# A change to a kernel

A Trainium2 kernel in Tile for eight cores. Each change is traced through the code before it is run; then its result is given, and at the end why.

## The inputs

From the reference program:

~~~python
kernel_name = 'mk_adj_preln_d4_adj_r2_e67ba2'
~~~

The reference program's inputs, by name, type and shape, before any split over the cores:

~~~text
x: bfloat16 [4096, 128]
adj: bfloat16 [4096, 4096]
L0_gnn_W1: bfloat16 [128, 256]
L0_gnn_b1: bfloat16 [256]
L0_gnn_W2: bfloat16 [256, 128]
L0_gnn_b2: bfloat16 [128]
L1_gnn_beta: bfloat16 [1]
L2_gnn_W: bfloat16 [2, 128, 64]
L2_gnn_a_self: bfloat16 [2, 64]
L2_gnn_a_neigh: bfloat16 [2, 64]
L2_gnn_bias: bfloat16 [128]
L3_gnn_W: bfloat16 [4, 128, 128]
L3_gnn_a_src: bfloat16 [4, 128]
L3_gnn_a_tgt: bfloat16 [4, 128]
~~~

## The kernel

This version passes the check below. Parts that the changes do not touch are left out, as marked.

~~~python
from contextlib import ExitStack
from concourse import mybir
import concourse.bass as bass
import concourse.kernels.custom_comms.mesh as mesh
F32 = mybir.dt.float32
BF = mybir.dt.bfloat16
F16 = mybir.dt.float16
A = mybir.AluOpType
AF = mybir.ActivationFunctionType
X = mybir.AxisListType.X
ET = mybir.EngineType
G = [list(range(8))]
STAGE = 4
THETA0 = 4.8828122e-4
NEG = 1e9
def input_shard_spec():
    s8 = ("core_a", "core_b", "hbm")
    return {"adj": (s8, None), "x": (s8, None)}
def kernel(tc, ins, outs):
    nc = tc.nc
    V, S, T, P = nc.vector, nc.scalar, nc.tensor, nc.gpsimd
    def gather(out, in_):
        mesh.tile_mesh_allgather_device(tc, out, in_, "R p f -> S p R f", replica_groups=G)
    class Fill:
        def __init__(self):
            self.q = []
        def __call__(self, n=1):
            for _ in range(min(n, len(self.q))):
                self.q.pop(0)()
    with ExitStack() as stk:
# ... lines 31 to 36 left out
        R0, R1, R2, R3, R4 = [big.tile([128, 16384], BF, name="R%d" % i) for i in range(5)]
        Lall = gp.tile([128, 8, 512], F16, name="Lall", tag="ga")
# ... lines 39 to 45 left out
        def load(eng, r):
            eng.dma_start(out=adjn[:, r], in_=adjd[:, :, r * 512:(r + 1) * 512])
        for r in range(3):
            load(nc.sync, r)
        W1b = R2[:, 0:256]
        W2b = R2[:, 256:512].rearrange("p (k d) -> p k d", k=2)
        b1 = lp.tile([1, 256], BF, name="b1")
        b2 = lp.tile([1, 128], BF, name="b2")
        beta = sb.tile([128, 1], F32, name="beta")
        bias2 = sb.tile([128, 128], F32, name="bias2")
        Wc2 = sb.tile([128, 2, 64], BF, name="Wc2")
        av2 = R2[:, 1024:1280].rearrange("p (k h d) -> p k h d", k=2, h=2)
        W3 = sb.tile([128, 4, 128], BF, name="W3")
        av3 = R2[:, 1280:2304].rearrange("p (k h d) -> p k h d", k=2, h=4)
        idf = sb.tile([128, 128], F32, name="idf")
# ... lines 61 to 63 left out
        P.dma_start(out=b1[:], in_=ins["L0_gnn_b1"].rearrange("(o f) -> o f", o=1))
        P.dma_start(out=b2[:], in_=ins["L0_gnn_b2"].rearrange("(o d) -> o d", o=1))
        P.dma_start(out=beta[:], in_=ins["L1_gnn_beta"][:].partition_broadcast(128))
        P.dma_start(out=bias2[:], in_=ins["L2_gnn_bias"][:].partition_broadcast(128))
        ones1 = sb.tile([128, 128], F32, name="ones1")
        V.memset(ones1[:], 1.0)
        epsln = sb.tile([128, 1], F32, name="epsln")
        V.memset(epsln[:], 1e-5)
        bad = sb.tile([128, 4], F32, name="bad")
        epsn = sb.tile([128, 1], F32, name="epsn")
        V.memset(epsn[:], 1e-7)
        idb = sb.tile([128, 128], BF, name="idb")
        id9 = sb.tile([128, 128], BF, name="id9")
        SEL = sb.tile([128, 512], BF, name="SEL")
        SPL = sb.tile([128, 4, 32], BF, name="SPL")
        RB = sb.tile([128, 2, 4, 32], BF, name="RB")
        wa2 = sb.tile([128, 4], F32, name="wa2")
        wa3 = sb.tile([128, 8], F32, name="wa3")
        junk = sb.tile([128, 128], F32, name="junk")
        junka = sb.tile([128, 128], F32, name="junka")
        Xr = sb.tile([128, 4, 128], F32, name="Xr")
        Q = sb.tile([128, 4, 128], F32, name="Q")
        rs = sb.tile([128, 4], F32, name="rs")
        def weights_dot(out, w, a):
            V.tensor_tensor_reduce(out=junk[:, 0:w.shape[-1]], in0=w, in1=a, scale=1.0, scalar=0.0,
                                   op0=A.mult, op1=A.add, accum_out=out)
        def small(name, shape=(128, 4)):
            return wk.tile(list(shape), F32, name=name)
        def dot4(out, in0, in1, scale):
            for b in range(4):
                V.tensor_tensor_reduce(out=junk[:], in0=in0(b), in1=in1(b), scale=scale, scalar=0.0,
                                       op0=A.mult, op1=A.add, accum_out=out[:, b:b + 1])
        def stats(src, parts=None):
            st, mv, lv = small("st", (128, 4, 6)), small("mv", (128, 4, 2)), small("lv")
            for b in range(4):
                if parts is None:
                    V.bn_stats(out=st[:, b, :], in_=src[:, b, :])
            for b in range(4):
                V.bn_aggr(out=mv[:, b, :], in_=st[:, b, :] if parts is None else parts[:, b])
            S.activation(out=lv[:], in_=mv[:, :, 1], func=AF.Ln, bias=epsln[:])
            S.activation(out=rs[:], in_=lv[:], func=AF.Exp, scale=-0.5)
            for b in range(4):
                V.tensor_scalar(out=Q[:, b, :], in0=src[:, b, :], scalar1=mv[:, b, 0:1], scalar2=0.0,
                                op0=A.subtract, op1=A.max)
        def sumsq_q(lo):
            ss = small("ssq")
            for b in range(2):
                S.activation(out=junka[:, lo:], in_=Q[:, b + 2, lo:], func=AF.Square, accum_out=ss[:, b + 2:b + 3])
            for b in range(2):
                V.tensor_tensor_reduce(out=junk[:, lo:], in0=Q[:, b, lo:], in1=Q[:, b, lo:], scale=1.0, scalar=0.0,
                                       op0=A.mult, op1=A.add, accum_out=ss[:, b:b + 1])
            return ss
        def split3(dst, src, shape):
            r = wk.tile(shape, F32, name="sp%d" % shape[1])
            V.tensor_copy(out=dst[0], in_=src)
            V.tensor_tensor(out=r[:], in0=src, in1=dst[0], op=A.subtract)
            V.tensor_copy(out=dst[1], in_=r[:])
            V.tensor_tensor(out=dst[2], in0=r[:], in1=dst[1], op=A.subtract)
        def tt(out, a, b, op):
            V.tensor_tensor(out=out[:], in0=a[:], in1=b[:], op=op)
        def log_gain(ss, name, between=None):
            lg, g = small(name + "l"), small(name)
            V.tensor_scalar(out=lg[:], in0=ss[:], scalar1=1e-14, scalar2=None, op0=A.max)
            S.activation(out=lg[:], in_=lg[:], func=AF.Ln)
            S.activation(out=g[:], in_=lg[:], func=AF.Exp, scale=-0.5)
            if between:
                between()
            V.tensor_scalar(out=g[:], in0=g[:], scalar1=THETA0, scalar2=1.0, op0=A.mult, op1=A.max)
            return g
        adjT = R1[:].rearrange("p (c i) -> p c i", i=512)
        EA = R2[:].rearrange("p (b r c q) -> p b r c q", b=4, r=8, c=4)
        mt = R4[:, 0:2048].rearrange("p (b j) -> p b j", b=4)
        amax = sb.tile([128, 4], BF, name="amax")
        T0 = sb.tile([128, 4], F32, name="T0")
        ps0 = l0.enter_context(tc.psum_pool(name="ps0", bufs=1))
        yps = [ps0.tile([128, 2, 128], F32, name="yps%d" % k) for k in range(2)]
# ... lines 140 to 142 left out
        def transposes(r):
            for c2 in (2 * r, 2 * r + 1):
                pt = pt0.tile([128, 2, 512], BF, name="pt", tag="pt")
                for k in range(2):
                    bj = (c2 * 2 + k) % 4
                    for b in range(4):
                        T.transpose(pt[:, k, b * 128:(b + 1) * 128],
                                    adjn[:, r, b, bj::4], idb[:])
                (S.copy if c2 % 2 == 0 or r < 2 else V.tensor_copy)(out=adjT[:, c2 * 2:c2 * 2 + 2, :], in_=pt[:])
        def rowmax(r):
            if r == 1:
                V.tensor_tensor(out=mt[:], in0=adjn[:, 0], in1=adjn[:, 1], op=A.max)
            elif r > 1:
                V.tensor_tensor(out=mt[:], in0=mt[:], in1=adjn[:, r], op=A.max)
        V.tensor_copy(out=idb[:], in_=idf[:])
        V.memset(SEL[:], 0.0)
        for t in (SPL, RB):
            P.memset(t[:], 0.0)
        P.memset(SPL[:, :, 6:13], 1.0)
        wp = pt0.tile([128, 512], F32, name="wp", tag="pt")
        for _ in range(5):
            T.matmul(wp[:], lhsT=idb[:], rhs=SEL[:], start=True, stop=True)
        stats(xb)
        ss = sumsq_q(1)
# ... lines 167 to 172 left out
        Lf = lp.tile([128, 4, 128], F32, name="Lf")
        L16 = lp.tile([128, 512], F16, name="L16")
# ... lines 175 to 181 left out
        hold = lp.tile([1, 4], F16, name="hold")
# ... lines 183 to 188 left out
        nc.sync.dma_start(out=W1b, in_=ins["L0_gnn_W1"][:, :])
        nc.sync.dma_start(out=W2b, in_=ins["L0_gnn_W2"].rearrange("(k f) d -> f k d", k=2))
        nc.sync.dma_start(out=Wc2[:], in_=ins["L2_gnn_W"].rearrange("h f d -> f h d"))
        nc.sync.dma_start(out=av2[:, 0], in_=ins["L2_gnn_a_self"].rearrange("h d -> (h d)").partition_broadcast(128))
# ... lines 193 to 196 left out
        def agg(r):
            for bj in range(4):
                c = r * 4 + bj
                for b in range(4):
                    T.matmul(y(b), lhsT=adjT[:, c, b * 128:(b + 1) * 128], rhs=Lall[:, r, bj * 128:(bj + 1) * 128],
                             start=(c == 0 and b % 2 == 0), stop=(c == 31 and b % 2 == 1), skip_group_check=True)
        def exp_adj(k, w=2):
            b, r = divmod(k, 8)
            S.activation(out=EA[:, b, r:r + w].rearrange("p r c q -> p r q c"),
                         in_=adjn[:, r:r + w, b, :].rearrange("p r (q c) -> p r q c", c=4), func=AF.Exp)
        fe = Fill()
        fe.q += [lambda k=k: exp_adj(2 * k) for k in (4, 8, 12, 5, 9, 13, 6, 10, 14, 7, 11, 15)]
        fe.q += [lambda k=k: exp_adj(k, 1) for k in range(8)]
        transposes(0)
        V.tensor_scalar(out=id9[:], in0=idf[:], scalar1=NEG, scalar2=None, op0=A.mult)
# ... lines 212 to 214 left out
        tt(LL, LL, ss0, A.mult)
        V.tensor_copy(out=Xr[:], in_=xb)
        for r in range(1, 3):
            transposes(r)
            rowmax(r)
        wp = pt0.tile([128, 512], F32, name="wp", tag="pt")
        for _ in range(6):
            T.matmul(wp[:], lhsT=idb[:], rhs=SEL[:], start=True, stop=True)
        for g in range(4):
            V.memset(SEL[32 * g:32 * g + 3, :], 1.0)
        for r in range(3, 8):
            for k in ((0, 1), (2,), (3,), (4,), (5,))[r - 3]:
                agg(k)
            transposes(r)
            rowmax(r)
            fe((0, 0, 1, 1, 0)[r - 3])
        agg(6)
        agg(7)
        lt.close()
        arow = sb.tile([128, 512], BF, name="arow")
        ps2 = l0.enter_context(tc.psum_pool(name="ps2", bufs=1))
        DT = adjT
        BT = R3[:].rearrange("p (c i) -> p c i", i=512)
        fv, fa, fm = Fill(), Fill(), Fill()
        order = [0, 2, 4, 6, 8, 10, 12, 14, 1, 3, 5, 7, 9, 11, 13, 15]
        def diff(q):
            sl = slice(q * 2, q * 2 + 2)
            V.tensor_tensor(out=DT[:, sl], in0=adjT[:, sl], in1=arow[:].unsqueeze(1).to_broadcast([128, 2, 512]),
                            op=A.subtract)
            if q in multiplied:
                fa.q.append(lambda: expd(q))
        def expd(q):
            sl = slice(q * 2, q * 2 + 2)
            S.activation(out=BT[:, sl], in_=DT[:, sl], func=AF.Exp, scale=NEG)
        multiplied = [order[n] for n in (1, 3, 5, 6, 8, 9, 11, 12, 14, 15)]
        for n in (1, 3, 5, 6, 8, 9, 0, 2, 4, 11, 7, 10, 12, 13, 14, 15):
            q = order[n]
            fv.q.append(lambda q=q: diff(q))
        def tree(*ws):
            for w in ws:
                V.tensor_tensor(out=mt[:, :, 0:w], in0=mt[:, :, 0:w], in1=mt[:, :, w:2 * w], op=A.max)
        def row_of_max():
            ap_ = ps2.tile([128, 512], F32, name="ap_", tag="ap")
            for b in range(4):
                T.matmul(ap_[:, b * 128:(b + 1) * 128], lhsT=amax[:, b:b + 1].to_broadcast([128, 128]), rhs=idb[:],
                         start=True, stop=True)
            S.copy(out=arow[:], in_=ap_[:])
        wps = ps2.tile([128, 512], F32, name="wps")
        def warm(n, wps=wps):
            for _ in range(n):
                T.matmul(wps[:], lhsT=idb[:], rhs=SEL[:], start=True, stop=True)
        def misc():
            V.tensor_scalar(out=T0[:], in0=amax[:], scalar1=-1.0, scalar2=1.0, op0=A.mult, op1=A.add)
            V.tensor_scalar(out=T0[:], in0=T0[:], scalar1=-1e9, scalar2=None, op0=A.mult)
            for h in range(2):
                V.memset(RB[:, h, :, 3 * h:3 * h + 3], 1.0)
                split3([RB[:, h, :, 9 + k] for k in range(3)], T0[:], [128, 4])
        def dots(k):
            for h in range(2):
                weights_dot(wa2[:, k * 2 + h:k * 2 + h + 1], Wc2[:, h, :], av2[:, k, h, :])
            for h in range(4):
                weights_dot(wa3[:, k * 4 + h:k * 4 + h + 1], W3[:, h, :], av3[:, k, h, :])
        fm.q += [misc] + [lambda k=k: dots(k) for k in range(2)]
        YY, YL = small("YY"), small("YL")
        warm(5)
        for b in range(4):
            S.activation(out=junka[:], in_=y(b), func=AF.Square, accum_out=YY[:, b:b + 1])
        dot4(YL, y, lambda b: Lf[:, b, :], 2.0)
        g2 = log_gain(YY, "g2", lambda: tree(256))
        ss3 = small("ss3")
        tt(ss3, g2, YY, A.mult)
        tt(ss3, ss3, YL, A.add)
        tt(ss3, ss3, g2, A.mult)
        tt(ss3, ss3, LL, A.add)
        V.tensor_scalar(out=ss3[:], in0=ss3[:], scalar1=1e-14, scalar2=None, op0=A.max)
        l3, rn3, n3, ep, em, f3 = [small(k) for k in ("l3", "rn3", "n3", "ep", "em", "f3")]
        S.activation(out=l3[:], in_=ss3[:], func=AF.Ln)
        S.activation(out=n3[:], in_=l3[:], func=AF.Exp, scale=0.5)
        S.activation(out=ep[:], in_=n3[:], func=AF.Exp)
        S.activation(out=em[:], in_=n3[:], func=AF.Exp, scale=-1.0)
        S.activation(out=rn3[:], in_=l3[:], func=AF.Exp, scale=-0.5)
        fe(1)
        Y = lp.tile([128, 4, 128], F32, name="Y")
        for b in range(4):
            V.scalar_tensor_tensor(out=Y[:, b, :], in0=y(b), scalar=g2[:, b:b + 1], in1=Lf[:, b, :],
                                   op0=A.mult, op1=A.add)
        tt(f3, ep, em, A.subtract)
        V.scalar_tensor_tensor(out=f3[:], in0=f3[:], scalar=0.5, in1=rn3[:], op0=A.mult, op1=A.mult)
        tt(ep, ep, em, A.add)
        for b in range(4):
            if b < 2:
                V.tensor_scalar(out=Y[:, b, :], in0=Y[:, b, :], scalar1=f3[:, b:b + 1], scalar2=None, op0=A.mult)
            else:
                S.activation(out=Y[:, b, :], in_=Y[:, b, :], func=AF.Copy, scale=f3[:, b:b + 1])
        V.tensor_scalar(out=Y[:, :, 0], in0=ep[:], scalar1=0.5, scalar2=None, op0=A.mult)
        fT = [lp.tile([128, 512], BF, name="fT%d" % k) for k in range(2)]
        t1 = [lp.tile([128, 2, 512], BF, name="t1%d" % k) for k in range(2)]
        with tc.psum_pool(name="ps1", bufs=1) as ps1:
            warm(12)
            op_ = ps1.tile([128, 512], F32, name="op_")
            w1p = [ps1.tile([128, 512], F32, name="w1p0"), None]
            for b in range(4):
                T.transpose(op_[:, b * 128:(b + 1) * 128], Y[:, b, :], idf[:])
            S.copy(out=fT[0][:], in_=op_[:])
            V.tensor_tensor(out=fT[1][:], in0=op_[:], in1=fT[0][:], op=A.subtract)
            tree(128, 64, 32)
            V.tensor_reduce(out=amax[:], in_=mt[:, :, 0:32], axis=X, op=A.max)
            row_of_max()
            fv(3)
            w1p[1] = ps2.tile([128, 512], F32, name="w1p1", tag="ap")
            tp = [ps1.tile([128, 2, 128], F32, name="tp%d" % k) for k in range(2)]
            for k in range(2):
                T.matmul(w1p[k][:], lhsT=b1[:, k * 128:(k + 1) * 128], rhs=SEL[0:1, :], start=True, stop=False)
            for b in range(4):
                T.matmul(tp[b // 2][:, b % 2, :], lhsT=SEL[0:1, 0:128], rhs=b2[:], start=(b % 2 == 0), stop=False,
                         skip_group_check=True)
            for p in range(2):
                for k in range(2):
                    T.matmul(w1p[k][:], lhsT=W1b[:, k * 128:(k + 1) * 128], rhs=fT[p][:], start=False, stop=(p == 1))
            for k in range(2):
                S.activation(out=t1[0][:, k, :], in_=w1p[k][:], func=AF.Relu)
                V.scalar_tensor_tensor(out=t1[1][:, k, :], in0=w1p[k][:], scalar=0.0, in1=t1[0][:, k, :],
                                       op0=A.max, op1=A.subtract)
            for k in range(2):
                for p in range(2):
                    for b in range(4):
                        T.matmul(tp[b // 2][:, b % 2, :], lhsT=t1[p][:, k, b * 128:(b + 1) * 128], rhs=W2b[:, k, :],
                                 start=False, stop=(k == 1 and p == 1), skip_group_check=True)
            fa(1)
            for k in range(2):
                V.tensor_tensor(out=Xr[:, 2 * k:2 * k + 2], in0=Xr[:, 2 * k:2 * k + 2], in1=tp[k][:], op=A.add)
        def finish(check=None, tail=None):
            ob = [sb.tile([128, 256], BF, name="ob%d" % k) for k in range(2)]
            oall = gp.tile([128, 2, 8, 256], BF, name="oall", tag="ga")
            def collect(tail=None):
                with tc.collective(replica_groups=G, shared_outs=[oall[:, 0], oall[:, 1]], sems=2) as cc:
                    incs = []
                    if tail:
                        tail(ob)
                    for k in range(2):
                        if not tail:
                            V.tensor_copy(out=ob[k][:], in_=Xr[:, 2 * k:2 * k + 2].rearrange("p b d -> p (b d)"))
                        incs.append(cc.remote_dma_broadcast_einops(oall[:, k], ob[k][:], remote_sem=cc.sems[k],
                                                                   repeat="R p f -> S p R f"))
                    for k in range(2):
                        cc.wait_inc(cc.sems[k], incs[k], acquire=[oall[:, k]])
                ov = outs[0].rearrange("(r p k b) d -> p r k (b d)", r=8, k=2, b=2)
                nc.sync.dma_start(out=ov[:, :, 0], in_=oall[:, 0])
                nc.scalar.dma_start(out=ov[:, :, 1], in_=oall[:, 1])
            collect(tail)
            if check:
                check(collect)
        X0 = ctx(tc.tile_pool(name="dram", bufs=1, space=bass.MemoryType.DRAM)).tile([128, 512], F32, name="X0")
        nc.sync.dma_start(out=X0[:], in_=Xr[:].rearrange("p b d -> p (b d)"))
        if STAGE == 1:
            fv(99)
            fm(9)
            fa(99)
            return finish()
        l0.close()
        l1 = ctx(ExitStack())
        lp = l1.enter_context(tc.sbuf_pool(name="l1", bufs=1))
        stats(Xr)
        ssn = sumsq_q(0)
        tt(r2_, rs, rs, A.mult)
# ... lines 380 to 382 left out
        S.activation(out=rnn[:], in_=rnn[:], func=AF.Exp, scale=-0.5)
        h1 = lp.tile([128, 4, 130], BF, name="h1")
        V.memset(h1[:, :, 128:130], 1.0)
        tt(rnn, rnn, rs, A.mult)
        xh = lp.tile([128, 4, 128], BF, name="xh")
        for b in range(2):
            V.tensor_scalar(out=xh[:, b, :], in0=Q[:, b, :], scalar1=rnn[:, b:b + 1], scalar2=None, op0=A.mult)
        for b in range(2, 4):
            S.activation(out=xh[:, b, :], in_=Q[:, b, :], func=AF.Copy, scale=rnn[:, b:b + 1])
        for b in range(4):
            S.activation(out=h1[:, b, 0:128], in_=Q[:, b, :], func=AF.Copy, scale=rs[:, b:b + 1])
        fa(2)
        xT = lp.tile([128, 512], BF, name="xT")
        xTb = lp.tile([128, 512], BF, name="xTb")
        betc = sb.tile([128, 1], F32, name="betc")
        with tc.psum_pool(name="ps3", bufs=1) as ps3:
            xp = ps3.tile([128, 512], BF, name="xp")
            wps = ps3.tile([128, 512], F32, name="wps1")
            warm(14, wps)
            for b in range(4):
                T.transpose(xp[:, b * 128:(b + 1) * 128], xh[:, b, :], idb[:])
            V.tensor_copy(out=xT[:], in_=xp[:])
            V.tensor_scalar(out=betc[:], in0=beta[:], scalar1=-20.0, scalar2=20.0, op0=A.max, op1=A.min)
            V.tensor_scalar(out=xTb[:], in0=xp[:], scalar1=betc[:], scalar2=None, op0=A.mult)
            warm(10, wps)
        xbuf = gp.tile([128, 2, 8, 256], BF, name="xbuf", tag="ga")
        hbuf = gp.tile([128, 2, 8, 260], BF, name="hbuf", tag="ga")
        xTa, h1a = [[t[:, k] for k in range(2)] for t in (xbuf, hbuf)]
        h1f = h1[:].rearrange("p b d -> p (b d)")
        with tc.collective(replica_groups=G, shared_outs=xTa + h1a, sems=4) as cc:
            incs = []
            for k, (o, i) in enumerate(((xTa[0], xT[:, 0:256]), (h1a[0], h1f[:, 0:260]),
                                        (xTa[1], xT[:, 256:512]), (h1a[1], h1f[:, 260:520]))):
                incs.append((cc.sems[k], cc.remote_dma_broadcast_einops(
                    o, i, remote_sem=cc.sems[k], repeat="R p f -> S p R f"), o))
            for sem, inc, o in incs:
                cc.wait_inc(sem, inc, acquire=[o])
        V.tensor_reduce(out=bad[:, 0:1], in_=ssn[:], axis=X, op=A.min)
        V.tensor_scalar(out=bad[:, 0:1], in0=bad[:, 0:1], scalar1=1e-2, scalar2=None, op0=A.is_lt)
        V.tensor_scalar(out=bad[:, 1:2], in0=beta[:], scalar1=beta[:], scalar2=400.0, op0=A.mult, op1=A.is_gt)
        for _ in range(3):
            fv(3)
            fa(1)
        fe(1)
        PT = R4[:].rearrange("p (c i) -> p c i", i=512)
        rec = small("rec")
        with tc.psum_pool(name="pc", bufs=3) as pc, tc.psum_pool(name="po", bufs=1) as po:
            o1 = [po.tile([128, 2, 130], F32, name="o1%d" % k) for k in range(2)]
            def cosine(n):
                c2 = order[n]
                r, e = divmod(c2, 2)
                cp = pc.tile([128, 2, 512], F32, name="cp")
                for k in range(2):
                    T.matmul(cp[:, k, :], lhsT=xTa[e][:, r, k * 128:(k + 1) * 128], rhs=xTb[:], start=True,
                             stop=c2 in multiplied)
                if c2 not in multiplied:
                    for k in range(2):
                        T.matmul(cp[:, k, :], lhsT=id9[:], rhs=DT[:, c2 * 2 + k, :], start=False, stop=True)
                sl = slice(c2 * 2, c2 * 2 + 2)
                S.activation(out=PT[:, sl], in_=cp[:], func=AF.Exp)
                if c2 in multiplied:
                    V.tensor_tensor(out=PT[:, sl], in0=PT[:, sl], in1=BT[:, sl], op=A.mult)
                fv(1)
                if n in (2, 3, 5, 7):
                    fa(1)
                if n in (7, 10, 13):
                    fm(1)
            def mix(n):
                c2 = order[n]
                r, e = divmod(c2, 2)
                for k in range(2):
                    for b in range(4):
                        T.matmul(o1[b // 2][:, b % 2, 0:129], lhsT=PT[:, c2 * 2 + k, b * 128:(b + 1) * 128],
                                 rhs=h1a[e][:, r, k * 130:k * 130 + 129], start=(n == 0 and k == 0 and b % 2 == 0),
                                 stop=(n == 15 and k == 1 and b % 2 == 1), skip_group_check=True)
# ... lines 458 to 465 left out
            for b in range(4):
                V.scalar_tensor_tensor(out=Xr[:, b, :], in0=o1[b // 2][:, b % 2, 0:128], scalar=rec[:, b:b + 1],
                                       in1=Xr[:, b, :], op0=A.mult, op1=A.add)
        if STAGE == 2:
            return finish()
        l1.close()
        l2 = ctx(ExitStack())
        lp = l2.enter_context(tc.sbuf_pool(name="l2", bufs=1))
        stats(Xr)
        HH = lp.tile([128, 4, 2, 66], BF, name="HH")
        LP = R4[:, 8192:9216].rearrange("p (r f) -> p r f", r=8)
        RAB = R4[:, 9216:10240].rearrange("p (h f) -> p h f", h=2)
        RCT = R4[:, 10240:11264].rearrange("p (h f) -> p h f", h=2)
# ... lines 479 to 481 left out
        nf = lp.tile([128, 32, 2], F32, name="nf")
        mu, r2 = [lp.tile([128, 2, 4], F32, name=k) for k in ("mu", "r2")]
        P.memset(RC4[:], 0.0)
        o2 = lp.tile([128, 4, 128], F32, name="o2")
        sn = lp.tile([128, 4, 4], F32, name="sn")
        hT = lp.tile([128, 512], F32, name="hT", tag="u")
        hTb, hb = [lp.tile([128, 512], BF, name=k) for k in ("hTb", "hb")]
        def row_side():
            split3([RB[:, :, :, 6 + k] for k in range(3)], sn[:, :, 0:2].rearrange("p b h -> p h b"), [128, 2, 4])
            V.tensor_copy(out=RB4[:], in_=RB[:].rearrange("p h b k -> p (h b) k").unsqueeze(2).to_broadcast(
                [128, 8, 4, 32]))
            V.tensor_scalar(out=RC4[:, :, :, 6:12], in0=RB4[:, :, :, 6:12], scalar1=-1.0, scalar2=None, op0=A.mult)
        with tc.psum_pool(name="ps4", bufs=1) as ps4:
            hp = [ps4.tile([128, 256], F32, name="hp%d" % k) for k in range(2)]
            wps = ps4.tile([128, 512], F32, name="wps4")
# ... lines 497 to 502 left out
            S.copy(out=hT[:, 256:512], in_=hp[1][:])
            fe(2)
            warm(2, wps)
            snp = ps4.tile([128, 4, 4], F32, name="snp")
# ... lines 507 to 513 left out
            hbp = ps4.tile([128, 512], BF, name="hbp")
# ... lines 515 to 517 left out
            hhp = ps4.tile([128, 4, 2, 64], F32, name="hhp")
            for b in range(4):
                T.matmul(hhp[:, b], lhsT=ones1[0:1, :], rhs=bias2[0:1, :], start=(b == 0), stop=False,
                         skip_group_check=True)
            for b in range(4):
                T.matmul(hhp[:, b], lhsT=hTb[:, b * 128:(b + 1) * 128], rhs=Wc2[:], start=False, stop=(b == 3),
                         skip_group_check=True)
            V.memset(HH[:, :, :, 64:66], 1.0)
# ... lines 526 to 528 left out
        HHa = gp.tile([128, 8, 528], BF, name="HHa", tag="ga")
        HHv = HHa[:].rearrange("p r (c h d) -> p r c h d", c=4, h=2)
        av = SPLa[:].rearrange("p r (c k) -> p (r c) k", c=4)[:, :, 0:6].rearrange("p c (h k) -> p c h k", k=3)
        M = R3[:].rearrange("p (c i) -> p c i", i=512)
        with tc.psum_pool(name="pt4", bufs=1) as pt4, tc.psum_pool(name="pz", bufs=3) as pz, \
# ... lines 534 to 536 left out
            lpp = pt4.tile([128, 8, 128], BF, name="lpp", tag="tp")
# ... lines 538 to 540 left out
            wz = pz.tile([128, 2, 512], F32, name="wz", tag="zp")
            warm(2, wz[:, 0])
            def chunk_max(eng, h, c):
                eng.tensor_scalar(out=M[:, c, :], in0=DT[:, c, :], scalar1=NEG, scalar2=nf[:, c, h:h + 1],
                                  op0=A.mult, op1=A.add)
            def fold(w, a, c):
                V.tensor_tensor(out=M[:, a:a + w], in0=M[:, a:a + w], in1=M[:, c:c + w], op=A.max)
            def chunk_max_pe(c2):
                mz = pz.tile([128, 2, 512], F32, name="mz", tag="zp")
                for k in range(2):
                    g, r = (c2 * 2 + k) % 4, c2 // 2
                    T.matmul(mz[:, k, :], lhsT=LP[32 * g:32 * g + 32, r, :], rhs=SEL[32 * g:32 * g + 32, :],
                             start=True, stop=False, tile_position=(32 * g, 0))
                for k in range(2):
                    T.matmul(mz[:, k, :], lhsT=id9[:], rhs=DT[:, c2 * 2 + k, :], start=False, stop=True)
                S.copy(out=M[:, c2 * 2:c2 * 2 + 2, :], in_=mz[:])
            def max_first():
# ... lines 558 to 571 left out
            def max_second():
                for c in range(16, 32):
                    chunk_max(P, 1, c)
                for c in (9, 10, 11, 0, 1, 2, 3):
                    chunk_max(V, 1, c)
                fold(4, 4, 8)
                for c in range(12, 16):
                    chunk_max(V, 1, c)
                for a, q in ((0, 3), (4, 4), (0, 5), (4, 6), (0, 7), (0, 1)):
                    fold(4, a, 4 * q)
                fold(2, 0, 2)
                fold(1, 0, 1)
            def row_side_t():
                rbp = pt4.tile([128, 2, 512], BF, name="rbp", tag="tp")
                for h in range(2):
                    for b in range(4):
                        T.transpose(rbp[:, h, b * 128:(b + 1) * 128], RB4[:, h * 4 + b].rearrange("p g k -> p (g k)"), idb[:])
                S.copy(out=RAB[:], in_=rbp[:])
            def max_tail_a(h):
                mp = pt4.tile([128, 4, 128], BF, name="mp", tag="tp")
# ... lines 592 to 602 left out
            def max_tail_b(h):
                rcp = pt4.tile([128, 512], BF, name="rcp", tag="tp")
                for b in range(4):
                    T.transpose(rcp[:, b * 128:(b + 1) * 128], RC4[:, h * 4 + b].rearrange("p g k -> p (g k)"), idb[:])
                V.tensor_copy(out=RCT[:, h, :], in_=rcp[:])
            zt = {}
            NDV = 6
            def scores_a(t):
                h, r = divmod(t, 8)
                zs = [pz.tile([128, 2, 512], F32, name="zp", tag="zp") for _ in range(2)]
# ... lines 613 to 616 left out
                def mask(n):
                    for q in range(n):
                        T.matmul(z(q), lhsT=id9[:], rhs=DT[:, r * 4 + q, :], start=(n == 4), stop=(n == 2))
                def side(R, start, stop):
                    for q in range(4):
                        T.matmul(z(q), lhsT=LP[32 * q:32 * q + 32, r, :], rhs=R[32 * q:32 * q + 32, h, :],
                                 start=start, stop=stop and q >= 2, tile_position=(32 * q, 0))
                if t < NDV:
                    mask(4)
                    side(RAB, False, False)
                else:
                    side(RAB, True, False)
                    side(RCT, False, True)
                    mask(2)
            def scores_c(t):
# ... lines 632 to 634 left out
                if t < NDV:
                    for q in range(4):
                        T.matmul(z(q), lhsT=LP[32 * q:32 * q + 32, r, :], rhs=RCT[32 * q:32 * q + 32, h, :],
                                 start=False, stop=True, tile_position=(32 * q, 0))
                else:
                    zm = R3[:, 8192 + t % 2 * 2048:10240 + t % 2 * 2048].bitcast(F32).rearrange("p (c i) -> p c i", c=2)
# ... lines 641 to 645 left out
            def context(t):
                h, r = divmod(t, 8)
                if r == 0:
                    oo[h] = po2.tile([128, 4, 66], F32, name="oo") if h == 0 else \
                        pt4.tile([128, 4, 66], F32, name="oo1", tag="tp")
                for q in range(4):
                    c = r * 4 + q
                    for b in range(4):
                        T.matmul(oo[h][:, b, 0:65], lhsT=PT[:, c % 16, b * 128:(b + 1) * 128], rhs=HHv[:, r, q, h, 0:65],
                                 start=(c == 0 and b == 0), stop=(c == 31 and b == 3), skip_group_check=True)
            oo = {}
            e2 = lp.tile([128, 4, 128], F32, name="e2", tag="u")
            def norm2(h, oo):
                hs = slice(h * 64, h * 64 + 64)
                V.reciprocal(out=r2[:, h, :], in_=oo[:, :, 64])
                V.tensor_tensor(out=o2[:, :, hs], in0=oo[:, :, 0:64],
                                in1=r2[:, h, :].unsqueeze(2).to_broadcast([128, 4, 64]), op=A.mult)
                V.tensor_scalar(out=e2[:, :, hs], in0=o2[:, :, hs], scalar1=0.0, scalar2=None, op0=A.min)
            st3 = lp.tile([128, 4, 2, 6], F32, name="st3")
            fd = Fill()
            def elu2(h):
                hs = slice(h * 64, h * 64 + 64)
                S.activation(out=e2[:, :, hs], in_=e2[:, :, hs], func=AF.Exp)
                V.scalar_tensor_tensor(out=o2[:, :, hs], in0=o2[:, :, hs], scalar=0.0, in1=Xr[:, :, hs],
                                       op0=A.max, op1=A.add)
                fd.q.append(lambda: V.tensor_tensor(out=Xr[:, :, hs], in0=e2[:, :, hs], in1=o2[:, :, hs], op=A.add))
                fd.q += [lambda b=b: V.bn_stats(out=st3[:, b, h, :], in_=Xr[:, b, hs]) for b in range(4)]
            max_first()
            row_side_t()
            scores_a(0)
            fe(5)
            wz = pz.tile([128, 2, 512], F32, name="wz", tag="zp")
            warm(5, wz[:, 0])
# ... lines 679 to 682 left out
            max_second()
            V.tensor_scalar(out=Xr[:], in0=Xr[:], scalar1=-1.0, scalar2=None, op0=A.add)
            scores_c(0)
            for t in range(16):
# ... lines 687 to 693 left out
                if t == 14:
                    wz = pz.tile([128, 2, 512], F32, name="wz", tag="zp")
# ... lines 696 to 705 left out
            elu2(1)
            fe(3)
            fd(9)
            stats(Xr, st3)
        if STAGE == 3:
            return finish()
# ... lines 712 to 716 left out
        FT = [R1[:, 0:8192], R1[:, 8192:16384], R4[:, 0:8192], R4[:, 8192:16384]]
        FT = [f.rearrange("p (c i) -> p c i", i=512) for f in FT]
        h3a = R3[:, 8192:12288].rearrange("p (r f) -> p r f", r=8)
        Gt = [R3[:, 12288 + 2048 * k:14336 + 2048 * k].rearrange("p (c d) -> p c d", d=128) for k in range(2)]
        hT3 = lp.tile([128, 512], F32, name="hT3", tag="acc")
        h3b = lp.tile([128, 512], BF, name="h3b")
        an = lp.tile([128, 4, 8], F32, name="an")
        am = lp.tile([32, 1], F32, name="am")
        agl = lp.tile([128, 18], F32, name="agl")
        agh = lp.tile([128, 8, 18], F32, name="agh")
        Ag = lp.tile([128, 4], F32, name="Ag")
        wA, u2, cn = [lp.tile([128, 4, 4], F32, name=k) for k in ("wA", "u2", "cn")]
        cr4 = lp.tile([4, 128], BF, name="cr4")
        g4 = lp.tile([4, 8, 128], BF, name="g4", tag="ok")
        cnb = lp.tile([128, 4, 4], BF, name="cnb")
        cbb = lp.tile([128, 4, 512], BF, name="cbb", tag="cbb")
        crows = {}
        def crow_gather(h):
            crows[h] = gp.tile([128, 8, 512], BF, name="crow", tag="ga")
            gather(crows[h][:], cbb[:, h, :])
        with tc.psum_pool(name="ps5", bufs=1) as ps5:
            hp = [ps5.tile([128, 256], F32, name="hp%d" % k) for k in range(2)]
            wps = ps5.tile([128, 512], F32, name="wps5")
# ... lines 740 to 747 left out
            warm(1, wps)
            fe(3)
            anp = ps5.tile([128, 4, 8], F32, name="anp")
            for b in range(4):
# ... lines 752 to 754 left out
            atp = ps5.tile([32, 128], F32, name="atp")
# ... lines 756 to 758 left out
            agp = ps5.tile([128, 4, 8], F32, name="agp")
# ... lines 760 to 762 left out
            gather(agh[:], agl[:])
            fe(2)
            V.tensor_reduce(out=Ag[:], in_=agh[:, :, 0:16].rearrange("p r (b h) -> p h r b", h=4), axis=mybir.AxisListType.XY,
                            op=A.max)
# ... lines 767 to 772 left out
            crp = ps5.tile([4, 128], BF, name="crp", tag="bp", bufs=2)
            T.transpose(crp[:], cnb[:, :, 0], idb[:])
            V.tensor_copy(out=cr4[:], in_=crp[:])
            def own_factors(h, bp):
                for b in range(4):
                    T.matmul(bp[:, b * 128:(b + 1) * 128], lhsT=cnb[:, b, h:h + 1].to_broadcast([128, 128]), rhs=idb[:],
                             start=True, stop=True)
                S.copy(out=cbb[:, h, :], in_=bp[:])
            warm(2, wps)
            own_factors(1, ps5.tile([128, 512], F32, name="bp", tag="bp", bufs=2))
            for h in range(2):
                crows[h] = gp.tile([128, 8, 512], BF, name="crow", tag="ga")
# ... lines 785 to 790 left out
        acc = lp.tile([128, 512], F32, name="acc")
        UT = lp.tile([128, 512], BF, name="UT")
        ve0 = lp.tile([128, 512], F32, name="ve0")
        lnq = lp.tile([128, 1], F32, name="lnq")
        V.memset(lnq[:], -1.3862943611198906)
        dl = lp.tile([128, 8, 16], F32, name="dl")
        rd = lp.tile([128, 8, 16], F32, name="rd")
# ... lines 798 to 802 left out
        def weights_max(s, b, lo=0, hi=2048):
            h, j0 = s // 2, (s % 2) * 2048
            cr = crows[h][:].rearrange("p r c -> p (r c)")
            V.tensor_scalar(out=Fn[s % 3][:, b, lo:hi], in0=cr[:, j0 + lo:j0 + hi], scalar1=wA[:, b, h:h + 1],
                            scalar2=u2[:, b, h:h + 1], op0=A.max, op1=A.mult)
        def weights_mul(s, b, lo=0, hi=2048, eng=None):
            f, j0 = Fn[s % 3][:, b, lo:hi], (s % 2) * 2048
            (eng or V).tensor_tensor(out=f, in0=f, in1=EAn[:, b, j0 + lo:j0 + hi], op=A.mult)
        def flip(s, c):
            fp = pf.tile([128, 512], BF, name="fp", tag="fp")
            for b in range(4):
                T.transpose(fp[:, b * 128:(b + 1) * 128], Fn[s % 3][:, b, c * 128:(c + 1) * 128], idb[:])
            return fp
        def unload(s, c, fp, dve):
            out, ac = FT[s % 4][:, c, :], dl[:, s, c:c + 1]
            if dve:
                V.tensor_scalar(out=out, in0=fp[:], scalar1=1.0, scalar2=0.0, op0=A.mult, op1=A.add, accum_out=ac)
            else:
                S.activation(out=out, in_=fp[:], func=AF.Copy, accum_out=ac)
        das = {}
        def den_send(s):
            das[s] = lp.tile([128, 8, 16], F32, name="da", tag="da", bufs=2)
            gather(das[s][:], dl[:, s, :])
        def den_recv(s):
            V.tensor_reduce(out=rd[:, s, :], in_=das[s][:].rearrange("p r c -> p c r"), axis=X, op=A.add)
            V.reciprocal(out=rd[:, s, :], in_=rd[:, s, :])
        def scale_pool(s):
            c0 = (s % 2) * 16
            for k in (0, 8):
                P.tensor_tensor(out=Gt[s % 2][:, k:k + 8], in0=h3v[:, c0 + k:c0 + k + 8, :],
                                in1=rd[:, s, k:k + 8].unsqueeze(2).to_broadcast([128, 8, 128]), op=A.mult)
        def scale_dve(s):
            c0 = (s % 2) * 16
            for c in range(16):
                V.tensor_scalar(out=Gt[s % 2][:, c, :], in0=h3v[:, c0 + c, :], scalar1=rd[:, s, c:c + 1], scalar2=None,
                                op0=A.mult)
        def sum_u(s, c):
            if s % 2 == 0 and c == 0:
                ups[s // 2] = pu.tile([128, 512], F32, name="up", tag="up", bufs=2)
            T.matmul(ups[s // 2][:], lhsT=Gt[s % 2][:, c, :], rhs=FT[s % 4][:, c, :],
                     start=(s % 2 == 0 and c == 0), stop=(s % 2 == 1 and c == 15))
        def vals_a(h):
            S.copy(out=UT[:], in_=ups[h][:])
        def vals_b(h):
            vst[h] = pu.tile([128, 512], F32, name="vp", tag="vp")
            for b in range(4):
                T.matmul(vst[h][:, b * 128:(b + 1) * 128], lhsT=idb[:], rhs=h3b[:, b * 128:(b + 1) * 128],
                         start=(b == 0), stop=False, skip_group_check=True)
            for b in range(4):
                T.matmul(vst[h][:, b * 128:(b + 1) * 128], lhsT=UT[:, b * 128:(b + 1) * 128], rhs=W3[:, h, :],
                         start=False, stop=True, skip_group_check=True)
        def vals_c(h):
            if h == 0:
                V.tensor_scalar(out=acc[:], in0=vst[h][:], scalar1=0.0, scalar2=None, op0=A.max)
            else:
                V.scalar_tensor_tensor(out=acc[:], in0=vst[h][:], scalar=0.0, in1=acc[:], op0=A.max, op1=A.add)
        ves = {}
        def vals_d(h):
            if h == 1:
                ve12 = lp.tile([128, 2, 512], F32, name="ve12", tag="cbb")
                ves[1], ves[2] = ve12[:, 0], ve12[:, 1]
            e = ve0[:] if h == 0 else ves[h]
            ves[h] = e
            S.activation(out=e, in_=vst[h][:], func=AF.Relu, scale=-1.0)
            S.activation(out=e, in_=e, func=AF.Exp, scale=-1.0)
        for r in range(8):
            rp = pu.tile([128, 512], F32, name="rp", tag="up", bufs=2)
# ... lines 870 to 873 left out
            if r == 3:
                fe(99)
        for lo, hi in ((0, 1024), (1024, 2048)):
            for b in (3, 0, 1, 2):
# ... lines 878 to 882 left out
        LAG = 10
        for s in range(8):
# ... lines 885 to 908 left out
            if s == 1:
                for h in (2, 3):
                    own_factors(h, pu.tile([128, 512], F32, name="bp", tag="vp"))
# ... lines 912 to 933 left out
        for c in range(16):
            sum_u(6, c)
        Xf = Xr[:].rearrange("p b d -> p (b d)")
        V.tensor_scalar(out=Xf, in0=Xf, scalar1=4.0, scalar2=-4.0, op0=A.mult, op1=A.add)
        for k in (acc[:], ves[0], ves[1]):
# ... lines 939 to 943 left out
        V.tensor_tensor(out=Xf, in0=Xf, in1=ves[2], op=A.add)
        V.tensor_reduce(out=bad[:, 0:1], in_=agh[:, :, 16:18], axis=mybir.AxisListType.XY, op=A.add)
        ok = lp.tile([128, 8, 16], F32, name="ok", tag="ok")
        V.tensor_scalar(out=ok[:], in0=rd[:], scalar1=1e-20, scalar2=None, op0=A.is_ge)
        V.scalar_tensor_tensor(out=ok[:], in0=rd[:], scalar=1e20, in1=ok[:], op0=A.is_le, op1=A.mult,
                               accum_out=bad[:, 1:2])
        V.scalar_tensor_tensor(out=bad[:, 2:3], in0=bad[:, 1:2], scalar=127.5, in1=bad[:, 0:1], op0=A.is_lt, op1=A.add)
        badp = pu.tile([1, 1], F32, name="badp", tag="up", bufs=2)
        T.matmul(badp[:], lhsT=bad[:, 2:3], rhs=ones1[:, 0:1], start=True, stop=True)
        flag = lp.tile([1, 1], mybir.dt.int32, name="flag")
        V.tensor_copy(out=flag[:], in_=badp[:])
        fl = nc.values_load(flag[0:1, 0:1], min_val=0, max_val=1 << 20)
        def tail(ob):
            vp = [pf.tile([128, 256], F32, name="vp%d" % k, tag="fp") for k in range(2)]
            for b in range(4):
                T.matmul(vp[b // 2][:, b % 2 * 128:b % 2 * 128 + 128], lhsT=idb[:], rhs=h3b[:, b * 128:(b + 1) * 128],
                         start=(b % 2 == 0), stop=False, skip_group_check=True)
            hs = [slice(k * 256, k * 256 + 256) for k in range(2)]
            for k in range(2):
                S.copy(out=UT[:, hs[k]], in_=ups[3][:, hs[k]])
                for b in (2 * k, 2 * k + 1):
                    T.matmul(vp[k][:, b % 2 * 128:b % 2 * 128 + 128], lhsT=UT[:, b * 128:(b + 1) * 128], rhs=W3[:, 3, :],
                             start=False, stop=True, skip_group_check=True)
            for k in range(2):
                S.activation(out=ve0[:, hs[k]], in_=vp[k][:], func=AF.Relu, scale=-1.0)
# ... lines 969 to 973 left out
        def safe_path():
# ... lines 975 to 977 left out
            def alloc(n):
                cur[0] += n
                return f4[:, cur[0] - n:cur[0]]
# ... lines 981 to 992 left out
            for r in range(8):
                load(nc.sync, r)
            nc.sync.dma_start(out=Xr[:].rearrange("p b d -> p (b d)"), in_=X0[:])
            with tc.psum_pool(name="sf", bufs=1) as sf:
                def pa():
                    return sf.tile([128, 512], F32, name="pa", tag="pa", bufs=2)
                for c in range(32):
                    tb = sf.tile([128, 512], BF, name="tb")
# ... lines 1001 to 1003 left out
                def row_of(dst, src):
                    p_ = pa()
                    for b in range(4):
                        V.tensor_copy(out=mb[:, 0:128], in_=src[:, b:b + 1].to_broadcast([128, 128]))
                        T.transpose(p_[:, b * 128:(b + 1) * 128], mb[:, 0:128], idf[:])
                    V.tensor_copy(out=dst, in_=p_[:])
                def norm():
                    stats(Xr)
                    V.tensor_tensor(out=hn, in0=Q[:], in1=rs[:].unsqueeze(2).to_broadcast([128, 4, 128]), op=A.mult)
                    p_ = pa()
                    for b in range(4):
                        T.transpose(p_[:, b * 128:(b + 1) * 128], hn[:, b, :], idf[:])
                    V.tensor_copy(out=hT, in_=p_[:])
                def row_attn(term, rhs, w):
                    def scores(r):
                        term(r, z4[0])
                        V.tensor_scalar(out=z4[1], in0=adjT[:, 4 * r:4 * r + 4], scalar1=-1.0, scalar2=1.0,
                                        op0=A.mult, op1=A.add)
                        V.scalar_tensor_tensor(out=z4[0], in0=z4[1], scalar=-1e9, in1=z4[0], op0=A.mult, op1=A.add)
# ... lines 1023 to 1035 left out
                    oo = [sf.tile([128, 2, 130], F32, name="oo%d" % k) for k in range(2)]
# ... lines 1037 to 1066 left out
                def term1(r, z):
                    for q in range(4):
                        p_ = pa()
                        T.matmul(p_[:], lhsT=hTa[:, r, q * 128:(q + 1) * 128], rhs=hT, start=True, stop=True)
                        V.tensor_scalar(out=mb, in0=srow, scalar1=ncs[:, r, q:q + 1], scalar2=1e-7, op0=A.mult, op1=A.add)
                        V.reciprocal(out=mb, in_=mb)
                        V.scalar_tensor_tensor(out=z[:, q], in0=p_[:], scalar=beta[:], in1=mb, op0=A.mult, op1=A.mult)
                row_attn(term1, lambda r, q: g1v[:, r].rearrange("p (c d) -> p c d", c=4)[:, q, 0:129], 129)
                V.tensor_tensor(out=Xr[:], in0=Xr[:], in1=o, op=A.add)
                norm()
                snv = sn[:, 0:16].rearrange("p (b k) -> p b k", b=4)
# ... lines 1078 to 1092 left out
                for h in range(2):
                    V.tensor_copy(out=nn[:, 0:4], in_=snv[:, :, h])
                    row_of(srow, nn[:, 0:4])
                    def term2(r, z):
                        for q in range(4):
                            V.tensor_scalar(out=z[:, q], in0=srow, scalar1=ncs[:, r, q * 4 + 2 + h:q * 4 + 3 + h],
                                            scalar2=None, op0=A.add)
# ... lines 1100 to 1104 left out
                    S.activation(out=e[:, :, 0:64], in_=e[:, :, 0:64], func=AF.Exp)
                    V.scalar_tensor_tensor(out=o[:, :, 0:64], in0=o[:, :, 0:64], scalar=0.0, in1=Xr[:, :, hs],
                                           op0=A.max, op1=A.add)
                    V.scalar_tensor_tensor(out=Xr[:, :, hs], in0=e[:, :, 0:64], scalar=-1.0, in1=o[:, :, 0:64],
                                           op0=A.add, op1=A.add)
                norm()
# ... lines 1111 to 1122 left out
                mx, cm, ds = [lp.tile([128, 32], F32, name=k, tag="sf" + k) for k in ("mx", "cm", "ds")]
# ... lines 1124 to 1128 left out
                    def scores3(r):
                        for q in range(4):
                            V.tensor_scalar(out=z4[0][:, q], in0=srow, scalar1=ncs[:, r, q * 4 + h:q * 4 + h + 1],
                                            scalar2=None, op0=A.add)
                        V.scalar_tensor_tensor(out=z4[0], in0=z4[0], scalar=0.2, in1=z4[0], op0=A.mult, op1=A.max)
                        V.tensor_tensor(out=z4[0], in0=z4[0], in1=adjT[:, 4 * r:4 * r + 4], op=A.add)
# ... lines 1135 to 1167 left out
        def check(collect):
            l3p.close()
            with tc.If(fl > 0):
                safe_path()
                collect()
        finish(check, tail)
~~~

## The check

Each version is built for the chip and then run in the instruction-level simulator with its race detector on. The run must end, and the outputs must be finite and agree with the reference within bounds. A version can fail by a data race, a semaphore race, a deadlock, NaN or inf, wrong values, a read of memory that it has not written, or a refusal by the build. The simulator fills memory that was never written with NaN and refuses most reads of bytes that still belong to an earlier tile. Tile gives a tile its slot at its first write; tiles of one tag take their slots in the order in which the code first writes them, while other ready work may be reordered; a deadlock over slots is found when the kernel is built.

## Change 1, to the kernel above

~~~diff
--- before.py
+++ after.py
@@ -277,7 +277,7 @@
         fm.q += [misc] + [lambda k=k: dots(k) for k in range(2)]
         YY, YL = small("YY"), small("YL")
         warm(5)
-        for b in range(4):
+        for b in (2, 3, 0, 1):
             S.activation(out=junka[:], in_=y(b), func=AF.Square, accum_out=YY[:, b:b + 1])
         dot4(YL, y, lambda b: Lf[:, b, :], 2.0)
         g2 = log_gain(YY, "g2", lambda: tree(256))
@@ -293,7 +293,6 @@
         S.activation(out=ep[:], in_=n3[:], func=AF.Exp)
         S.activation(out=em[:], in_=n3[:], func=AF.Exp, scale=-1.0)
         S.activation(out=rn3[:], in_=l3[:], func=AF.Exp, scale=-0.5)
-        fe(1)
         Y = lp.tile([128, 4, 128], F32, name="Y")
         for b in range(4):
             V.scalar_tensor_tensor(out=Y[:, b, :], in0=y(b), scalar=g2[:, b:b + 1], in1=Lf[:, b, :],
@@ -306,27 +305,25 @@
                 V.tensor_scalar(out=Y[:, b, :], in0=Y[:, b, :], scalar1=f3[:, b:b + 1], scalar2=None, op0=A.mult)
             else:
                 S.activation(out=Y[:, b, :], in_=Y[:, b, :], func=AF.Copy, scale=f3[:, b:b + 1])
+        fe(1)
         V.tensor_scalar(out=Y[:, :, 0], in0=ep[:], scalar1=0.5, scalar2=None, op0=A.mult)
         fT = [lp.tile([128, 512], BF, name="fT%d" % k) for k in range(2)]
         t1 = [lp.tile([128, 2, 512], BF, name="t1%d" % k) for k in range(2)]
         with tc.psum_pool(name="ps1", bufs=1) as ps1:
             warm(12)
             op_ = ps1.tile([128, 512], F32, name="op_")
-            w1p = [ps1.tile([128, 512], F32, name="w1p0"), None]
+            w1p = [ps1.tile([128, 512], F32, name="w1p%d" % k) for k in range(2)]
             for b in range(4):
                 T.transpose(op_[:, b * 128:(b + 1) * 128], Y[:, b, :], idf[:])
             S.copy(out=fT[0][:], in_=op_[:])
             V.tensor_tensor(out=fT[1][:], in0=op_[:], in1=fT[0][:], op=A.subtract)
             tree(128, 64, 32)
             V.tensor_reduce(out=amax[:], in_=mt[:, :, 0:32], axis=X, op=A.max)
-            row_of_max()
-            fv(3)
-            w1p[1] = ps2.tile([128, 512], F32, name="w1p1", tag="ap")
-            tp = [ps1.tile([128, 2, 128], F32, name="tp%d" % k) for k in range(2)]
+            tp = ps1.tile([128, 4, 128], F32, name="tp")
             for k in range(2):
                 T.matmul(w1p[k][:], lhsT=b1[:, k * 128:(k + 1) * 128], rhs=SEL[0:1, :], start=True, stop=False)
             for b in range(4):
-                T.matmul(tp[b // 2][:, b % 2, :], lhsT=SEL[0:1, 0:128], rhs=b2[:], start=(b % 2 == 0), stop=False,
+                T.matmul(tp[:, b, :], lhsT=SEL[0:1, 0:128], rhs=b2[:], start=(b == 0), stop=False,
                          skip_group_check=True)
             for p in range(2):
                 for k in range(2):
@@ -335,14 +332,14 @@
                 S.activation(out=t1[0][:, k, :], in_=w1p[k][:], func=AF.Relu)
                 V.scalar_tensor_tensor(out=t1[1][:, k, :], in0=w1p[k][:], scalar=0.0, in1=t1[0][:, k, :],
                                        op0=A.max, op1=A.subtract)
+            row_of_max()
             for k in range(2):
                 for p in range(2):
                     for b in range(4):
-                        T.matmul(tp[b // 2][:, b % 2, :], lhsT=t1[p][:, k, b * 128:(b + 1) * 128], rhs=W2b[:, k, :],
+                        T.matmul(tp[:, b, :], lhsT=t1[p][:, k, b * 128:(b + 1) * 128], rhs=W2b[:, k, :],
                                  start=False, stop=(k == 1 and p == 1), skip_group_check=True)
-            fa(1)
             for k in range(2):
-                V.tensor_tensor(out=Xr[:, 2 * k:2 * k + 2], in0=Xr[:, 2 * k:2 * k + 2], in1=tp[k][:], op=A.add)
+                V.tensor_tensor(out=Xr[:, 2 * k:2 * k + 2], in0=Xr[:, 2 * k:2 * k + 2], in1=tp[:, 2 * k:2 * k + 2], op=A.add)
         def finish(check=None, tail=None):
             ob = [sb.tile([128, 256], BF, name="ob%d" % k) for k in range(2)]
             oall = gp.tile([128, 2, 8, 256], BF, name="oall", tag="ga")
@@ -391,7 +388,6 @@
             S.activation(out=xh[:, b, :], in_=Q[:, b, :], func=AF.Copy, scale=rnn[:, b:b + 1])
         for b in range(4):
             S.activation(out=h1[:, b, 0:128], in_=Q[:, b, :], func=AF.Copy, scale=rs[:, b:b + 1])
-        fa(2)
         xT = lp.tile([128, 512], BF, name="xT")
         xTb = lp.tile([128, 512], BF, name="xTb")
         betc = sb.tile([128, 1], F32, name="betc")
@@ -420,9 +416,9 @@
         V.tensor_reduce(out=bad[:, 0:1], in_=ssn[:], axis=X, op=A.min)
         V.tensor_scalar(out=bad[:, 0:1], in0=bad[:, 0:1], scalar1=1e-2, scalar2=None, op0=A.is_lt)
         V.tensor_scalar(out=bad[:, 1:2], in0=beta[:], scalar1=beta[:], scalar2=400.0, op0=A.mult, op1=A.is_gt)
-        for _ in range(3):
+        for n in range(4):
             fv(3)
-            fa(1)
+            fa(2 - n % 2)
         fe(1)
         PT = R4[:].rearrange("p (c i) -> p c i", i=512)
         rec = small("rec")
~~~

### Trace

1. The hunks, in order.
   - (a) The Square loop over `y(b)` runs b = 2, 3, 0, 1. It touches `junka`, `YY` and the two `yps` banks.
   - (b) `fe(1)` moves from before `Y` to after the `f3` scaling. It touches EA (R2), `adjn` and the ScalarE queue.
   - (c) `w1p[1]` becomes a tile of `ps1`. Before, it took tag "ap" of `ps2`.
   - (d) `tp` becomes one `[128, 4, 128]` F32 tile. Before, it was two `[128, 2, 128]` tiles.
   - (e) `row_of_max()` moves after the Relu loop, and `fv(3)` leaves this block.
   - (f) `start=(b == 0)` applies in the single `tp` bank, and the final adds read `tp[:, 2 * k:2 * k + 2]`.
   - (g) `fa(1)` and `fa(2)` are removed.
   - (h) The loop before the cosine stage becomes four trips of `fv(3)` and `fa(2 - n % 2)`.

2. Hunk (a). Each trip writes one column `YY[:, b:b + 1]`, and {2, 3, 0, 1} covers all four. `junka` is scratch, rewritten by the same engine and never read here. `dot4` reads `y` from b = 0 on VectorE while ScalarE starts at b = 2. Could the two engines meet in one PSUM bank? ScalarE comes to b = 0 later, and VectorE to b = 2. The Trainium skill's PSUM page counts even read against read as a collision. Tile orders any two engines on one bank of a tensor, and both accesses are ordinary traced reads of `yps` tiles. The new order changes only which bank is contended when. Closed by that tracking.

3. Hunk (b). The fill queue `fe.q` holds 12 two-wide entries, then 8 one-wide. Pops so far: `fe((0, 0, 1, 1, 0)[r - 3])` gives 2, and the moved `fe(1)` takes the third, 2*12 = 24, so b = 3, r = 0. It writes EA columns from 3*4096 = 12288 to 13311. Do W1b (R2 columns 0–255), W2b (256–511), av2 or av3 (up to 2303) lie there? They do not. Only `exp_adj(k, 1)`, entries 13 to 20, write columns below 4096. `fe(1)` before the cosine stage makes 4 pops and the later `fe(2)` 6, so that region is written well after `dots`. The pop count is unchanged by the move.

4. Hunks (c) and (d), banks. `ps0` has `yps0` and `yps1`: 2 banks. `ps2` has tag "ap" and `wps`: 2 banks. `ps1` before: `op_`, `w1p0`, `tp0`, `tp1`, 4 banks. After: `op_`, `w1p0`, `w1p1`, `tp`. The new `tp` is 4*128*4 = 2048 bytes, exactly one bank, so again 4. The sum of the printed tiles stays 8 of 8 (lines 140 to 142 are left out, but the change adds no bank to them). Do the two `w1p` tiles share a slot by tag? They carry distinct names `w1p0` and `w1p1` with bufs=1, in the same form as the `yps` list, whose two tiles live together through the aggregation. Both `w1p` tiles are first written by the bias matmuls and released after the Relu and the subtract. No later tile waits on either inside the pool.

5. Hunk (f), accumulation bits. Bias matmuls: b = 0 has start=True and clears the bits of the whole 2 KiB bank on all four quadrants, then writes columns 0–127. b = 1, 2, 3 have start=False and write columns 128–255, 256–383, 384–511. Their bits are clear, so they overwrite, as the PSUM page states for a single first matmul per bank. Could b = 1 run ahead of b = 0? All four need the same `SEL` and `b2`, the code issues b = 0 first, and the tile gets its slot at that first write. The PSUM and TensorE pages say matmuls complete in program order. The W2 trips k = 0, p = 0, b = 0 through k = 1, p = 1, b = 3 use start=False and add 4 products on each column block. No second start falls in this bank, so nothing is cleared midway.

6. The reading adds. For k = 0, `tp[:, 0:2]` is `[128, 2, 128]`, as is `Xr[:, 0:2]`; for k = 1 they are 2:4. One operand is in PSUM and one in SBUF, which VectorE allows. Both reads follow every matmul through the dependency on the tile. No TensorE write to `tp` comes after them.

7. Hunk (e). `row_of_max` reads `amax`, written by `V.tensor_reduce` before the Relu loop. TensorE writes four disjoint columns of `ap_` with start=True, each complete in itself, so the cleared bits do no harm. `S.copy` then writes `arow`. Is there a wait cycle? VectorE runs `tree` and the reduce before the subtracts on `t1[1]`; ScalarE does both Relus, then the copy; TensorE needs only `amax` at that place. All the edges point backwards in program order. Tag "ap" now has a single user in the printed code, so no slot wait remains on it.

8. Does anything read `arow` or a differenced DT before it is written? The first `diff` now comes after the stage-2 collective. `arow` lives in `sb`, so `l0.close()` does not free it, and `ap_` is read by `S.copy` before that close. `agg` has read `adjT` as the raw matrix before the first in-place subtract. `misc` reads `amax`, not `arow`.

9. Hunks (g) and (h), run by hand. `fv.q` is n = 1, 3, 5, 6, 8, 9, 0, 2, 4, 11, 7, 10, 12, 13, 14, 15. Loop trip 0: diffs 1, 3, 5; `fa(2)` does exponentials 1, 3. Trip 1: diffs 6, 8, 9; `fa(1)` does 5. Trip 2: diffs 0, 2, 4; `fa(2)` does 6, 8. Trip 3: diffs 11, 7, 10; `fa(1)` does 9, leaving 11 queued. The totals are 12 diffs and 6 exponentials, equal to the old 3 + 9 and 1 + 2 + 3.

10. Is each cosine trip supplied? Trip 0 uses DT 0 and its `fv(1)` does diff 12; trip 1 uses BT 1 and does diff 13. Trip 2 uses DT 2, does diff 14, and its `fa(1)` does exponential 11. Trip 3 uses BT 3, does diff 15, and exponential 12 follows. Trips 5 and 7 do exponentials 14 and 15. Trips 4, 7, 10, 13 find DT 4, 7, 10, 13 ready; trips 11, 12, 14, 15 find their BT ready. A short queue would have left NaN or raw data in BT or DT respectively; none occurs. The loop's `n` cannot leak, since the fills bind `q=q` and `expd` takes the `q` local to `diff`.

11. BT (R3) and PT (R4, over `mt`): the moved writes to BT come later than before, and the last `tree` and the reduce precede every PT write. Tile orders both.

12. Weighing. The riskiest new access is the one-bank `tp`, closed by its single `start=(b == 0)` ahead of disjoint columns; next is the shifted fill order, closed by the equal counts of 12 and 6. No fault was met, so a pass is the forecast, with a little left for lines 140 to 142.

Verdict before the run: it passes the check (chance of passing: 92 in 100).

### Result

The version passed the check.

## Why change 1 passed

A near version read memory that it had not written, or went out of bounds:

~~~text
concourse.bass_interp.WorkerFailure: Worker process crashed during simulation: 1 (exit code 1), 2 (exit code 1), 3 (exit code 1), 4 (exit code 1), 5 (exit code 1), 6 (exit code 1), 7 (exit code 1), 8 (exit code 1)
Worker 1 raised RuntimeError: Attempt to read data for sbuf tensor R3_114 (id: 9) accessed memory that's uninitialized
(The other workers' errors are in this exception's `raised`, and on stderr.)
~~~

From that version to this one:

~~~diff
--- before.py
+++ after.py
@@ -389,5 +389,4 @@
         for b in range(4):
             S.activation(out=h1[:, b, 0:128], in_=Q[:, b, :], func=AF.Copy, scale=rs[:, b:b + 1])
-        fa(2)
         xT = lp.tile([128, 512], BF, name="xT")
         xTb = lp.tile([128, 512], BF, name="xTb")
@@ -418,7 +417,7 @@
         V.tensor_scalar(out=bad[:, 0:1], in0=bad[:, 0:1], scalar1=1e-2, scalar2=None, op0=A.is_lt)
         V.tensor_scalar(out=bad[:, 1:2], in0=beta[:], scalar1=beta[:], scalar2=400.0, op0=A.mult, op1=A.is_gt)
-        for _ in range(4):
+        for n in range(4):
             fv(3)
-            fa(1)
+            fa(2 - n % 2)
         fe(1)
         PT = R4[:].rearrange("p (c i) -> p c i", i=512)
~~~

The easiest place to break was the supply of `expd` calls. `BT` (R3) is written only by `expd`, and `V.tensor_tensor(out=PT[:, sl], in0=PT[:, sl], in1=BT[:, sl], op=A.mult)` reads it for the ten entries of `multiplied`. By the code, `Fill` pops `min(n, len(self.q))`, so a call on an empty queue is silently lost.

`fa(2 - n % 2)` pops 2, 1, 2, 1 = 6 before the cosines, and `if n in (2, 3, 5, 7)` adds 4: ten. Every pop falls after its `diff` and before its multiply.

The near version kept `fa(2)` where no `diff` had yet run, so it popped 0. Its loop's `fa(1)` gave 4 and the cosines 4: eight. The exponentials for n = 14 and 15 were never issued. The message, an uninitialized read of `R3_114`, fits. It does not name the reader; likely it is the multiply at n = 14, chunks 26 and 27, since `order[14]` is 13.

The single-bank `tp` also holds: `start=(b == 0)` clears the bank's bits once, and later blocks overwrite disjoint columns, as the Trainium skill's PSUM page states.

The trace in hindsight. The forecast was right. Steps 9 and 10 decided it: recounted, 12 diffs and 6 exponentials precede the cosines, then 4 diffs and 4 exponentials fall in trips 0 to 3 and 2, 3, 5, 7, each ahead of its use. Step 10 also foresaw the near failure, "A short queue would have left NaN or raw data in BT"; the message shows the unwritten case. Step 4's total of 8 banks relied in part on left-out lines 140 to 142; the build's acceptance settles it. Step 5's order of the bias matmuls is supported by the finite, agreeing result in the simulator; the chip was not run.

To carry over. When fill calls move relative to the calls that feed their queue, recount the effective pops trip by trip: a pop from an empty queue is lost, and a buffer read later may then never be written.
